# A change to a kernel

A Trainium2 kernel in raw Bass. Each change is traced through the code before it is run; then its result is given, and at the end why.

## The inputs

The reference program's inputs, by name, type and shape:

~~~text
L0_attn_x: float32 [4, 1024, 128]
L0_attn_ln_gamma: float32 [128]
L0_attn_ln_beta: float32 [128]
L0_attn_w_qkv: float32 [128, 3072]
L0_attn_w_out: float32 [1024, 128]
L0_attn_b_out: float32 [128]
L0_ffn_w_gate: float32 [352, 128]
L0_ffn_w_up: float32 [352, 128]
L0_ffn_w_down: float32 [128, 352]
~~~

## The kernel

This version passes the check below.

~~~python
from contextlib import ExitStack
import numpy as np
import concourse.bass as bass
from concourse import mybir
F32 = mybir.dt.float32
F32R = mybir.dt.float32r
I32 = mybir.dt.int32
ALU = mybir.AluOpType
ACT = mybir.ActivationFunctionType
AX = mybir.AxisListType
PART = 128
BATCH, TOKENS, D = 4, 1024, 128
HEADS, HD = 16, 64
INNER = HEADS * HD
FFN = 352
BLOCK = 16
EPS = 1e-5
SCALE = HD ** -0.5
TILES = BATCH * TOKENS // PART
TPB = TOKENS // PART
PPB = HEADS // 2
PAIRS = BATCH * PPB
JT = TOKENS // PART
CH = 512
RING = 4
KSL = [(0, 128), (128, 128), (256, FFN - 256)]
GT = 4
GROUPS = TILES // GT
ROUND_C = 1.5 * 2.0 ** 22
TIES_DOWN = 1.0 - 2.0 ** -22
EXPONENT = 0x7F800000
RSQRT_SEED = 0x5F3759DF
def wait(engine, semaphore, value):
    if not isinstance(value, int) or value > 0:
        engine.wait_ge(semaphore, value)
def waits(engine, *pairs):
    values = [address(engine, value) for _, value in pairs]
    for (semaphore, _), value in zip(pairs, values):
        wait(engine, semaphore, value)
def address(engine, value):
    if isinstance(value, int):
        return value
    value = engine.snap(value)
    engine.compute_val(value)
    return value
def block_program(nc, ctx, x_d, gamma_d, beta_d, wqkv_d, wout_d, bout_d, wg_d, wu_d, wd_d,
                  cos_d, sin_d, ident_d, sums_d, recips_d, out_d):
    def sb(name, shape, dt=F32):
        return ctx.enter_context(nc.sbuf_tensor(name, shape, dt))
    def sem(name):
        return ctx.enter_context(nc.semaphore(name))
    resid = sb("resid", [PART, TILES, D])
    xnT = sb("xnT", [PART, TILES * PART])
    cos = sb("cos", [PART, TOKENS])
    sin = sb("sin", [PART, TOKENS])
    ident = sb("ident", [PART, PART])
    ones_r = sb("ones_r", [PART, PART], F32R)
    ones = sb("ones", [PART, HD])
    gamma = sb("gamma", [PART, 1])
    beta = sb("beta", [PART, 1])
    bout = sb("bout", [PART, D])
    xbT = sb("xbT", [PART, 2, TOKENS])
    wqkv = sb("wqkv", [PART, 2, 3, PART])
    wout = sb("wout", [PART, D])
    kq = sb("kq", [PART, 4, TOKENS])
    raw, swp = [kq[:, 1], kq[:, 3]], [kq[:, 0], kq[:, 2]]
    stack1 = sb("stack1", [PART, 2, 2, 2, TOKENS], F32R)
    stack2 = sb("stack2", [PART, 2, 2, 2, TOKENS], F32R)
    v = sb("v", [PART, 2, JT, PART])
    negmax2 = sb("negmax2", [PART, 2, TPB, 2])
    negmax = sb("negmax", [PART, 2, TPB])
    diag = sb("diag", [PART, 2, 2, GT, PART], F32R)
    probs = sb("probs", [PART, RING, 2, TOKENS])
    psum_keys = sb("psum_keys", [PART, 2, TOKENS])
    oT = sb("oT", [PART, TOKENS])
    rsum = sb("rsum", [PART, TOKENS])
    spread = sb("spread", [PART, 2 * TOKENS // PART])
    stats = sb("stats", [PART, TPB, 6])
    mv = sb("mv", [PART, 2, TPB])
    small = sb("small", [PART, 8, 8])
    amax = sb("amax", [PART, 96])
    qscale = sb("qscale", [PART, 96])
    qrecip = sb("qrecip", [PART, 96])
    wgT = sb("wgT", [PART, FFN])
    wuT = sb("wuT", [PART, FFN])
    wdT = sb("wdT", [PART, 3, D])
    pool0 = probs[:, 0].rearrange("p a n -> p (a n)")
    pool1 = probs[:, 1].rearrange("p a n -> p (a n)")
    pool2 = probs[:, 2].rearrange("p a n -> p (a n)")
    pool3 = probs[:, 3].rearrange("p a n -> p (a n)")
    st = [ctx.enter_context(nc.psum_tensor(f"st{i}", [PART, CH], F32)) for i in range(4)]
    po = [ctx.enter_context(nc.psum_tensor(f"po{i}", [PART, CH], F32)) for i in range(2)]
    ms = [ctx.enter_context(nc.psum_tensor(f"ms{i}", [PART, CH], F32)) for i in range(2)]
    consts_in, x_in, ffw_in = sem("consts_in"), sem("x_in"), sem("ffw_in")
    step = sem("step")
    const_done, k2_ones = sem("const_done"), sem("k2_ones")
    bias_added = sem("bias_added")
    xn_done, xnT_ps, xnT_done = sem("xn_done"), sem("xnT_ps"), sem("xnT_done")
    wq_done, wT_ps, wT_done = sem("wq_done"), sem("wT_ps"), sem("wT_done")
    pair_in, wout_in = [sem("even_pair_in"), sem("odd_pair_in")], sem("wout_in")
    kq_ps, kq_raw, swap_in = sem("kq_ps"), sem("kq_raw"), sem("swap_in")
    v_ps, v_ready = sem("v_ps"), sem("v_ready")
    rotated, hi_done = sem("rotated"), sem("hi_done")
    k_lo_done, q_lo_done = sem("k_lo_done"), sem("q_lo_done")
    stack1_in, stack2_in = [sem("stack1a_in"), sem("stack1b_in")], sem("stack2_in")
    max_ps, max_done = sem("max_ps"), sem("max_done")
    diag_done, nm_ps, negm_ready = sem("diag_done"), sem("nm_ps"), sem("negm_ready")
    st_ps, exp_done, pv_ps, key_sum = sem("st_ps"), sem("exp_done"), sem("pv_ps"), sem("key_sum")
    sum_ps, sum_copied, recip_done = sem("sum_ps"), sem("sum_copied"), sem("recip_done")
    sums_out, sums_in, recips_out, recips_in = (sem(n) for n in ("sums_out", "sums_in", "recips_out", "recips_in"))
    o_copied = sem("o_copied")
    norm_done, op_ps, acc_done = sem("norm_done"), sem("op_ps"), sem("acc_done")
    yq_done, yT_ps, yT_done = sem("yq_done"), sem("yT_ps"), sem("yT_done")
    gu_ps, eg_done, h_done = sem("gu_ps"), sem("eg_done"), sem("h_done")
    hq_done, hT_ps, hT_done = sem("hq_done"), sem("hT_ps"), sem("hT_done")
    down_ps, y_done, stored = sem("down_ps"), sem("y_done"), sem("stored")
    LOOP_FROM, LOOP_TO = 1, PAIRS // 2 - 1
    UNITS = {
        (0, 0): "V0", (0, 1): "V1", (0, 3): "M0 M1", (1, 0): "M2 M3", (1, 1): "M4", (1, 2): "M5 K0",
        (1, 3): "K1", (2, 0): "M6 M7", (2, 1): "K2", (2, 2): "K3 M8", (2, 3): "M9", (3, 0): "S0 S1",
        (3, 1): "M10", (3, 2): "M11 M12", (3, 3): "M13", (4, 0): "M14 M15", (4, 1): "M16", (4, 2): "M17",
        (4, 3): "B0 B1", (5, 0): "M18 M19", (5, 1): "M20", (5, 2): "M21 M22", (5, 3): "M23",
        (6, 0): "O0", (6, 1): "O1", (6, 2): "M24 M25", (6, 3): "M26", (7, 0): "M27 M28", (7, 1): "M29",
        (7, 2): "M30 M31"}
    HI_AT = [(4, 0), (5, 2)]
    BEFORE = ((-2, 0), (-1, 1), (0, 0), (1, 1))
    AFTER = ((PAIRS - 2, 0), (PAIRS - 1, 1), (PAIRS, 0))
    def over_pairs(engine, pair):
        for P, par in BEFORE:
            pair(P, par)
        with engine.Fori(LOOP_FROM, LOOP_TO) as i:
            pair(2 * i, 0)
            pair(2 * i + 1, 1)
        for P, par in AFTER:
            pair(P, par)
    def parts(P):
        return tuple(not isinstance(P, int) or 0 <= P + d < PAIRS for d in (0, 1, 2, -1))
    block = ctx.enter_context(nc.Block())
    @block.sync
    def _(sp):
        for tile, src in ((ident, ident_d), (cos, cos_d), (sin, sin_d)):
            sp.dma_start(tile[:, :], src).then_inc(consts_in, 16)
        sp.dma_start(gamma[:, :], gamma_d.rearrange("(d a) -> d a", a=1)).then_inc(consts_in, 16)
        sp.dma_start(beta[:, :], beta_d.rearrange("(d a) -> d a", a=1)).then_inc(consts_in, 16)
        sp.dma_start(bout[:, :], bout_d.partition_broadcast(PART)).then_inc(consts_in, 16)
        sp.dma_start(resid[:, :, :], x_d.rearrange("b (t p) d -> p (b t) d", p=PART)).then_inc(x_in, 16)
        wait(sp, const_done, 1)
        for m, w in enumerate((wg_d, wu_d)):
            for c, (k0, kn) in enumerate(KSL):
                sp.dma_start(pool0[0:kn, (3 * m + c) * D:(3 * m + c + 1) * D],
                             w[k0:k0 + kn, :]).then_inc(ffw_in, 16)
        sp.dma_start(pool0[:, 6 * D:6 * D + FFN], wd_d).then_inc(ffw_in, 16)
        def load_pair(X, xpar, before):
            batch_at = address(sp, ((X // PPB) % BATCH) * TOKENS)
            w_at = address(sp, (X % PPB) * PART)
            wait(sp, v_ps, 2 * before + 2)
            sp.dma_start(xbT[:, xpar, :], xnT[:, bass.ds(batch_at, TOKENS)]).then_inc(pair_in[xpar], 16)
            sp.dma_start(wqkv[:, xpar, :, :],
                         wqkv_d.rearrange("d (s c) -> d s c", s=3)[:, :, bass.ds(w_at, PART)])\
              .then_inc(pair_in[xpar], 16)
        def pair(P, par):
            has_p, has_n, has_l, has_f = parts(P)
            N, L, npar = P + 1, P + 2, 1 - par
            if has_n:
                waits(sp, (k_lo_done, N + 1), (q_lo_done, N + 1), (st_ps, 32 * P))
                for a in range(2):
                    head = kq[HD * a:HD * a + HD]
                    for rows, slots in ((slice(0, HD), slice(0, 4, 2)), (slice(HD, PART), slice(1, 3))):
                        sp.dma_start(stack1[rows, npar, a].bitcast(F32), head[:, slots]).then_inc(stack1_in[a], 16)
                for a in range(2):
                    head = kq[HD * a:HD * a + HD]
                    sp.dma_start(stack2[0:HD, npar, a].bitcast(F32), head[:, 0:4:3]).then_inc(stack2_in, 16)
            if has_l and not (isinstance(P, int) and P + 3 >= PAIRS):
                load_pair(P + 3, npar, N)
            if has_l:
                wait(sp, kq_raw, 4 * L + 4)
                for a in range(4):
                    b = a ^ 1
                    sp.dma_start(kq[32 * a:32 * a + 32, 0:4:2, :], kq[32 * b:32 * b + 32, 1:4:2, :])\
                      .then_inc(swap_in, 16)
            if has_f:
                F = P - 1
                wait(sp, sum_copied, 2 * F + 2)
                sp.dma_start(sums_d, rsum[0:PART:HD, :]).then_inc(sums_out, 16)
                wait(sp, sums_out, 16 * F + 16)
                sp.dma_start(spread[:, :], sums_d.rearrange("a (p j) -> (a p) j", j=16)).then_inc(sums_in, 16)
                wait(sp, recip_done, F + 1)
                sp.dma_start(recips_d.rearrange("a (p j) -> (a p) j", j=16), spread[:, :]).then_inc(recips_out, 16)
                wait(sp, recips_out, 16 * F + 16)
                for a in range(2):
                    sp.dma_start(rsum[HD * a:HD * a + HD, :], recips_d[a, :].partition_broadcast(HD))\
                      .then_inc(recips_in, 16)
            if has_p:
                wo_at = address(sp, (P % PPB) * PART)
                wait(sp, op_ps, 2 * P)
                sp.dma_start(wout[:, :], wout_d[bass.ds(wo_at, PART), :]).then_inc(wout_in, 16)
        sp.wait_ge(xnT_done, 2 * BATCH)
        load_pair(0, 0, -2)
        over_pairs(sp, pair)
        with sp.Fori(0, GROUPS) as g:
            tile_at = address(sp, g * GT)
            sp.wait_ge(y_done, GT * g + GT)
            sp.dma_start(out_d[bass.ds(tile_at, GT), :, :].rearrange("t p d -> p t d"),
                         resid[:, bass.ds(tile_at, GT), :]).then_inc(stored, 16)
        sp.wait_ge(stored, 16 * GROUPS)
    @block.gpsimd
    def _(pool):
        nc.gpsimd.memset(ones[:, :], 1.0)
        nc.gpsimd.memset(ones_r[:, :].bitcast(F32), 1.0)
        nc.gpsimd.memset(pool0[:, :], 0.0).then_inc(const_done, 1)
        pool.wait_ge(x_in, 16)
        pool.wait_ge(consts_in, 96)
        with pool.Fori(0, BATCH) as b:
            pool.wait_ge(xn_done, 2 * b + 2)
            t = resid[:, bass.ds(b * TPB, TPB), :]
            nc.gpsimd.tensor_tensor(t, t, bout[:, :].unsqueeze(1).broadcast_to([PART, TPB, D]), ALU.add)\
              .then_inc(bias_added, 1)
        adds = 2 * (JT - 1)
        LO_AT = 3
        def add_tile(P, jt):
            wait(pool, exp_done, 32 * P + 4 * jt + 4)
            if jt == 1:
                wait(pool, sum_ps, 2 * P)
            for a in range(2):
                first = probs[:, 0, a, :] if jt == 1 else psum_keys[:, a, :]
                if jt > 1:
                    pool.wait_ge(key_sum, adds * P + 2 * (jt - 2) + a + 1)
                nc.gpsimd.tensor_tensor(psum_keys[:, a, :], first, probs[:, jt % RING, a, :], ALU.add)\
                  .then_inc(key_sum, 1)
        def pair(P, par):
            has_p, has_n, has_l, has_f = parts(P)
            for jt in range(1, JT):
                if has_p:
                    add_tile(P, jt)
                if has_l and jt == LO_AT:
                    wait(pool, hi_done, 2 * (P + 2) + 1)
                    nc.gpsimd.tensor_tensor(raw[0], raw[0], swp[0], ALU.subtract).then_inc(k_lo_done, 1)
        over_pairs(pool, pair)
    @block.scalar
    def _(act):
        act.wait_ge(consts_in, 96)
        with act.Fori(0, BATCH) as b:
            for c in range(2):
                act.wait_ge(xnT_ps, 2 * b + c + 1)
                nc.scalar.activation(xnT[:, bass.ds(b * TOKENS + c * CH, CH)], ms[c][:, :], ACT.Identity,
                                     bias=beta[:, 0:1], scale=gamma[:, 0:1]).then_inc(xnT_done, 1)
        for m, wT in enumerate((wgT, wuT)):
            act.wait_ge(wT_ps, m + 1)
            nc.scalar.activation(wT[:, :], st[m][:, 0:FFN], ACT.Copy).then_inc(wT_done, 1)
        act.wait_ge(wT_ps, 3)
        nc.scalar.activation(wdT[:, :, :].rearrange("p c d -> p (c d)")[:, 0:256], st[2][:, 0:256], ACT.Copy).then_inc(wT_done, 1)
        kn = KSL[2][1]
        nc.scalar.activation(wdT[0:kn, 2, :], st[2][0:kn, 256:384], ACT.Copy).then_inc(wT_done, 1)
        def exp(P, par, jt, g):
            a, c = g // 2, g % 2
            wait(act, st_ps, 32 * P + 4 * jt + g + 1)
            if g == 0:
                wait(act, pv_ps, JT * P + jt - RING + 1)
                if jt >= RING:
                    wait(act, key_sum, 14 * P + 2 * max(jt - RING, 1))
                else:
                    wait(act, key_sum, 14 * (P - 1) + 2 * (jt + RING))
            nc.scalar.activation(probs[:, jt % RING, a, bass.ts(c, CH)], st[g][:, :], ACT.Exp,
                                 scale=SCALE).then_inc(exp_done, 1)
        def kq_evac(L, u):
            s, c = u // 2, u % 2
            wait(act, kq_ps, 4 * L + u + 1)
            if u == 0:
                for semaphore in (*stack1_in, stack2_in):
                    wait(act, semaphore, 32 * L)
            nc.scalar.activation(raw[s][:, bass.ts(c, CH)], ms[u % 2][:, :], ACT.Copy).then_inc(kq_raw, 1)
        def v_evac(N, npar, h):
            wait(act, v_ps, 2 * N + h + 1)
            if h == 0:
                wait(act, pv_ps, JT * (N - 1))
            nc.scalar.activation(v[:, npar, 4 * h:4 * h + 4, :],
                                 ms[h][:, :].rearrange("p (t d) -> p t d", t=4), ACT.Copy).then_inc(v_ready, 1)
        def hi(N, s):
            wait(act, rotated, 2 * N + s + 1)
            nc.scalar.activation(swp[s].bitcast(F32R), raw[s], ACT.Copy).then_inc(hi_done, 1)
        def sum_copy(F, c):
            wait(act, sum_ps, 2 * F + c + 1)
            wait(act, norm_done, 2 * (F - 1) + c + 1)
            nc.scalar.activation(rsum[:, bass.ts(c, CH)], ms[c][:, :], ACT.Copy).then_inc(sum_copied, 1)
        def negm_copy(N, npar, u):
            a, c = u // 2, u % 2
            wait(act, nm_ps, 4 * N + u + 1)
            if u == 0:
                wait(act, st_ps, 32 * (N - 1))
            nc.scalar.activation(stack2[HD:PART, npar, a, 1, bass.ts(c, CH)], ms[u % 2][HD:PART, :],
                                 ACT.Copy).then_inc(negm_ready, 1)
        def pair(P, par):
            has_p, has_n, has_l, has_f = parts(P)
            N, L, F, npar = P + 1, P + 2, P - 1, 1 - par
            if has_f:
                for c in range(2):
                    wait(act, pv_ps, JT * (F + 1))
                    if c == 0:
                        wait(act, op_ps, 2 * F)
                    nc.scalar.activation(oT[:, bass.ts(c, CH)], po[c][:, :], ACT.Copy).then_inc(o_copied, 1)
            for jt in range(JT):
                for g in range(4):
                    if has_p:
                        exp(P, par, jt, g)
                    for unit in UNITS.get((jt, g), "").split():
                        kind, u = unit[0], int(unit[1:])
                        if kind == "V" and has_n:
                            v_evac(N, npar, u)
                        if kind == "S" and has_f:
                            sum_copy(F, u)
                        if kind == "K" and has_l:
                            kq_evac(L, u)
                        if kind == "B" and has_n:
                            negm_copy(N, npar, u)
                    if has_l and (jt, g) in HI_AT:
                        hi(L, HI_AT.index((jt, g)))
            if has_n:
                negm_copy(N, npar, 2)
                negm_copy(N, npar, 3)
        over_pairs(act, pair)
        with act.Fori(0, GROUPS) as g:
            act.wait_ge(yT_ps, g + 1)
            nc.scalar.activation(pool1[:, 0:GT * PART], ms[0][:, :], ACT.Copy).then_inc(yT_done, 1)
            for t in range(GT):
                act.wait_ge(gu_ps, GT * g + t + 1)
                nc.scalar.activation(pool2[:, t * FFN:(t + 1) * FFN], st[2 * (t % 2)][:, 0:FFN], ACT.Exp,
                                     scale=-1.0).then_inc(eg_done, 1)
            for t in range(GT):
                act.wait_ge(hT_ps, GT * g + t + 1)
                nc.scalar.activation(pool3[:, t * 384:t * 384 + 256], po[t % 2][:, 0:256],
                                     ACT.Copy)
                nc.scalar.activation(pool3[0:kn, t * 384 + 256:t * 384 + 384], po[t % 2][0:kn, 256:384],
                                     ACT.Copy).then_inc(hT_done, 1)
    @block.vector
    def _(dve):
        chain = [0, None]
        def link(ins):
            ins.then_inc(step, 1)
            chain[0] += 1
            dve.wait_ge(step, chain[0] if chain[1] is None else chain[1] + chain[0])
        def loop(n, per, body):
            base = chain[0]
            with dve.Fori(0, n) as i:
                chain[0], chain[1] = base, i * per
                body(i)
            assert chain[0] - base == per, chain[0] - base
            chain[0], chain[1] = base + n * per, None
        def rsqrt(y, t, a):
            link(nc.vector.tensor_scalar(y.bitcast(I32), t.bitcast(I32), 1, None, ALU.logical_shift_right))
            link(nc.vector.tensor_scalar(y.bitcast(I32), y.bitcast(I32), -1.0, float(RSQRT_SEED),
                                         ALU.mult, ALU.add))
            for _ in range(3):
                link(nc.vector.scalar_tensor_tensor(a, y, -0.5, y, ALU.mult, ALU.mult))
                link(nc.vector.tensor_tensor(a, a, t, ALU.mult))
                link(nc.vector.scalar_tensor_tensor(y, a, 1.5, y, ALU.add, ALU.mult))
        def mean_and_rstd(t0, n, twice):
            for t in range(n):
                nc.vector.bn_stats(stats[:, t, :], resid[:, t0 + t, :] if isinstance(t0, int)
                                   else resid[:, bass.ds(t0 + t, 1), :].rearrange("p a d -> p (a d)"))\
                  .then_inc(step, 1)
                chain[0] += 1
            dve.wait_ge(step, chain[0] if chain[1] is None else chain[1] + chain[0])
            me, se, mo, so = (stats[:, 0:n, i] for i in (1, 2, 4, 5))
            mean, dev = mv[:, 0, 0:n], small[:, 4, 0:n]
            link(nc.vector.tensor_tensor(mean, me, mo, ALU.add))
            link(nc.vector.tensor_scalar(mean, mean, 0.5, None, ALU.mult))
            link(nc.vector.tensor_tensor(dev, me, mo, ALU.subtract))
            link(nc.vector.scalar_tensor_tensor(dev, dev, 0.25, dev, ALU.mult, ALU.mult))
            link(nc.vector.tensor_tensor(mv[:, 1, 0:n], se, so, ALU.add))
            link(nc.vector.scalar_tensor_tensor(mv[:, 1, 0:n], mv[:, 1, 0:n], 1.0 / D, dev, ALU.mult, ALU.add))
            var = mv[:, 1, 0:n]
            t, a, r, s = (small[:, i, 0:n] for i in range(4))
            link(nc.vector.tensor_scalar(t, var, EPS, None, ALU.add))
            rsqrt(r, t, a)
            if twice:
                link(nc.vector.tensor_tensor(a, r, r, ALU.mult))
                link(nc.vector.tensor_tensor(t, a, var, ALU.mult))
                link(nc.vector.tensor_scalar(t, t, EPS, None, ALU.add))
                rsqrt(s, t, a)
                link(nc.vector.tensor_tensor(r, r, s, ALU.mult))
            return r
        def quantise(x, out, work, blocks):
            am, sc, rs = (b[:, 0:blocks] for b in (amax, qscale, qrecip))
            def bc(s):
                return s.unsqueeze(2).broadcast_to([PART, blocks, BLOCK])
            def blocked(y):
                return y.rearrange("p (b k) -> p b k", k=BLOCK)
            link(nc.vector.tensor_reduce(am, blocked(x), AX.X, ALU.max, apply_absolute_value=True))
            link(nc.vector.tensor_scalar(sc, am, 1.0 / 6.0, 1e-12, ALU.mult, ALU.max))
            link(nc.vector.reciprocal(rs, sc))
            link(nc.vector.tensor_scalar(rs, rs, TIES_DOWN, None, ALU.mult))
            link(nc.vector.tensor_tensor(blocked(out), blocked(x), bc(rs), ALU.mult))
            link(nc.vector.tensor_scalar(work.bitcast(I32), out.bitcast(I32), EXPONENT, None, ALU.bitwise_and))
            link(nc.vector.tensor_scalar(work, work, 1.0, ROUND_C, ALU.max, ALU.mult))
            link(nc.vector.tensor_tensor(out, out, work, ALU.add))
            link(nc.vector.tensor_tensor(out, out, work, ALU.subtract))
            return nc.vector.tensor_tensor(blocked(out), blocked(out), bc(sc), ALU.mult)
        link(nc.vector.memset(stack2[HD:PART, :, :, 0].bitcast(F32), 0.0))
        nc.vector.memset(stack2[HD:HD + 1, :, :, 0].bitcast(F32), 1.0).then_inc(k2_ones, 1)
        dve.wait_ge(x_in, 16)
        xn = pool3[:, 0:TOKENS].rearrange("p (t d) -> p t d", d=D)
        per = TPB + 6 + 1 + 11 + 3 + 11 + 1 + 6
        chain_base = chain[0]
        with dve.Fori(0, BATCH) as b:
            chain[0], chain[1] = chain_base, b * per
            r = mean_and_rstd(b * TPB, TPB, True)
            for h in range(2):
                for t in range(4 * h, 4 * h + 4):
                    ins = nc.vector.tensor_scalar(xn[:, t, :],
                                                  resid[:, bass.ds(b * TPB + t, 1), :].rearrange("p a d -> p (a d)"),
                                                  mv[:, 0, t:t + 1], r[:, t:t + 1], ALU.subtract, ALU.mult)
                    if t % 4 < 3:
                        ins.then_inc(step, 1)
                        chain[0] += 1
                    else:
                        ins.then_inc(xn_done, 1)
            dve.wait_ge(step, chain[1] + chain[0])
            dve.wait_ge(xn_done, 2 * b + 2)
            dve.wait_ge(xnT_ps, 2 * b + 2)
        assert chain[0] - chain_base == per, chain[0] - chain_base
        chain[0], chain[1] = chain_base + BATCH * per, None
        dve.wait_ge(ffw_in, 16 * 7)
        quantise(pool0[:, 0:6 * D], pool1[:, 0:6 * D], pool2[:, 0:6 * D], 6 * D // BLOCK).then_inc(wq_done, 1)
        dve.wait_ge(wq_done, 1)
        quantise(pool0[:, 6 * D:6 * D + FFN], pool1[:, 6 * D:6 * D + FFN], pool2[:, 0:FFN],
                 FFN // BLOCK).then_inc(wq_done, 1)
        dve.wait_ge(wT_ps, 3)
        dve.wait_ge(consts_in, 96)
        def mark(ins):
            ins.then_inc(step, 1)
            chain[0] += 1
            return chain[0] if chain[1] is None else chain[1] + chain[0]
        def row_maxima(N, a, units):
            for u in units:
                t, half = (u % 16) // 2, u % 2
                dve.wait_ge(max_ps, 32 * N + u + 1)
                nc.vector.tensor_reduce(negmax2[:, a, t, half:half + 1], ms[u % 2][:, :], AX.X, ALU.max,
                                        negate=True).then_inc(max_done, 1)
        def diagonals(N, a):
            dve.wait_ge(max_done, 32 * N + 16 * a + 16)
            link(nc.vector.tensor_tensor(negmax[:, a, :], negmax2[:, a, :, 0], negmax2[:, a, :, 1], ALU.min))
            for c in range(2):
                wait(dve, nm_ps, 4 * N + 2 * a + c - 3)
                nc.vector.tensor_tensor(diag[:, a, c, :, :],
                                        ident[:, :].unsqueeze(1).broadcast_to([PART, GT, PART]),
                                        negmax[:, a, 4 * c:4 * c + 4].unsqueeze(2).broadcast_to([PART, GT, PART]),
                                        ALU.mult).then_inc(diag_done, 1)
        def pair(P, par):
            has_p, has_n, has_l, has_f = parts(P)
            N, L, F, npar = P + 1, P + 2, P - 1, 1 - par
            def maxima(first, last):
                if has_n:
                    row_maxima(N, first // 16, range(first, last + 1))
            def rope_cos(s):
                if has_l:
                    dve.wait_ge(swap_in, 64 * L + 64)
                    return mark(nc.vector.tensor_tensor(raw[s], raw[s], cos[:, :], ALU.mult))
            def rope_sin(s):
                if has_l:
                    return mark(nc.vector.tensor_tensor(swp[s], swp[s], sin[:, :], ALU.mult))
            def rope_add(s, products):
                if has_l:
                    dve.wait_ge(step, products)
                    nc.vector.tensor_tensor(raw[s], raw[s], swp[s], ALU.add).then_inc(rotated, 1)
            def reciprocals():
                if has_f:
                    dve.wait_ge(sums_in, 16 * F + 16)
                    nc.vector.reciprocal(spread[:, :], spread[:, :]).then_inc(recip_done, 1)
            def normalise(c):
                if has_f:
                    dve.wait_ge(recips_in, 32 * F + 32)
                    dve.wait_ge(o_copied, 2 * F + c + 1)
                    o = oT[:, bass.ts(c, CH)]
                    nc.vector.tensor_tensor(o, o, rsum[:, bass.ts(c, CH)], ALU.mult).then_inc(norm_done, 1)
            def accumulate(h):
                if has_f:
                    if isinstance(P, int) and P == 1:
                        dve.wait_ge(bias_added, BATCH)
                    else:
                        wait(dve, acc_done, 2 * F)
                    dve.wait_ge(op_ps, 2 * F + h + 1)
                    t = resid[:, bass.ds((F // PPB) * TPB + 4 * h, 4), :]
                    nc.vector.tensor_tensor(t, ms[h][:, :].rearrange("p (t d) -> p t d", t=4), t, ALU.add)\
                      .then_inc(acc_done, 1)
            maxima(0, 9)
            rope_cos(0)
            maxima(10, 11)
            products = rope_sin(0)
            maxima(12, 13)
            rope_add(0, products)
            maxima(14, 15)
            if has_n:
                diagonals(N, 0)
            reciprocals()
            rope_cos(1)
            maxima(16, 17)
            products = rope_sin(1)
            maxima(18, 19)
            rope_add(1, products)
            maxima(20, 21)
            normalise(0)
            normalise(1)
            maxima(22, 23)
            accumulate(0)
            accumulate(1)
            maxima(24, 29)
            if has_l:
                dve.wait_ge(hi_done, 2 * L + 2)
                nc.vector.tensor_tensor(raw[1], raw[1], swp[1], ALU.subtract).then_inc(q_lo_done, 1)
            maxima(30, 31)
            if has_n:
                diagonals(N, 1)
        STEPS = 6
        for P, par in BEFORE:
            pair(P, par)
        base = chain[0]
        with dve.Fori(LOOP_FROM, LOOP_TO) as i:
            chain[0], chain[1] = base, (i - LOOP_FROM) * (2 * STEPS)
            pair(2 * i, 0)
            pair(2 * i + 1, 1)
        assert chain[0] - base == 2 * STEPS
        chain[0], chain[1] = base + (LOOP_TO - LOOP_FROM) * 2 * STEPS, None
        for P, par in AFTER:
            pair(P, par)
        dve.wait_ge(acc_done, 2 * PAIRS)
        dve.wait_ge(exp_done, 32 * PAIRS)
        dve.wait_ge(key_sum, 14 * PAIRS)
        dve.wait_ge(pv_ps, JT * PAIRS)
        y, yq, work = pool0[:, 0:GT * D], pool0[:, GT * D:2 * GT * D], pool0[:, 2 * GT * D:3 * GT * D]
        eg = pool2[:, 0:GT * FFN]
        h = kq[:, 0:2].rearrange("p s n -> p (s n)")[:, 0:GT * FFN]
        hq = kq[:, 2:4].rearrange("p s n -> p (s n)")[:, 0:GT * FFN]
        per = GT + 6 + 1 + 11 + GT + 9 + GT * 3 + 9
        base = chain[0]
        with dve.Fori(0, GROUPS) as g:
            chain[0], chain[1] = base, g * per
            r = mean_and_rstd(g * GT, GT, False)
            for t in range(GT):
                nc.vector.tensor_scalar(y[:, t * D:(t + 1) * D],
                                        resid[:, bass.ds(g * GT + t, 1), :].rearrange("p a d -> p (a d)"),
                                        mv[:, 0, t:t + 1], r[:, t:t + 1], ALU.subtract, ALU.mult).then_inc(step, 1)
                chain[0] += 1
            dve.wait_ge(step, chain[1] + chain[0])
            quantise(y, yq, work, GT * D // BLOCK).then_inc(yq_done, 1)
            dve.wait_ge(yq_done, g + 1)
            for t in range(GT):
                e = eg[:, t * FFN:(t + 1) * FFN]
                hh = h[:, t * FFN:(t + 1) * FFN]
                dve.wait_ge(eg_done, GT * g + t + 1)
                link(nc.vector.tensor_scalar(e, e, 1.0, None, ALU.add))
                link(nc.vector.reciprocal(e, e))
                link(nc.vector.tensor_tensor(hh, st[2 * (t % 2)][:, 0:FFN], e, ALU.mult))
                nc.vector.tensor_tensor(hh, st[2 * (t % 2) + 1][:, 0:FFN], hh, ALU.mult).then_inc(h_done, 1)
            dve.wait_ge(h_done, GT * g + GT)
            quantise(h, hq, eg, GT * FFN // BLOCK).then_inc(hq_done, 1)
            for t in range(GT):
                dve.wait_ge(down_ps, GT * g + t + 1)
                x1 = resid[:, bass.ds(g * GT + t, 1), :].rearrange("p a d -> p (a d)")
                nc.vector.tensor_tensor(x1, ms[1][:, (t % 4) * D:(t % 4 + 1) * D], x1, ALU.add)\
                  .then_inc(y_done, 1)
            dve.wait_ge(hq_done, g + 1)
        assert chain[0] - base == per, chain[0] - base
    @block.tensor
    def _(pe):
        mm = nc.tensor.matmul
        pe.wait_ge(consts_in, 96)
        pe.wait_ge(const_done, 1)
        pe.wait_ge(k2_ones, 1)
        xn = pool3[:, 0:TOKENS].rearrange("p (t d) -> p t d", d=D)
        with pe.Fori(0, BATCH) as b:
            for c in range(2):
                pe.wait_ge(xn_done, 2 * b + c + 1)
                for t in range(4):
                    last = nc.tensor.transpose(ms[c][:, t * PART:(t + 1) * PART], xn[:, 4 * c + t, :], ident[:, :])
                last.then_inc(xnT_ps, 1)
            pe.wait_ge(xnT_done, 2 * b + 2)
        pe.wait_ge(wq_done, 2)
        for m in range(2):
            for c, (k0, kn) in enumerate(KSL):
                last = nc.tensor.transpose(st[m][:, k0:k0 + kn], pool1[0:kn, (3 * m + c) * D:(3 * m + c + 1) * D],
                                           ident[0:kn, 0:kn])
            last.then_inc(wT_ps, 1)
        for c, (k0, kn) in enumerate(KSL):
            last = nc.tensor.transpose(st[2][0:kn, c * D:(c + 1) * D], pool1[:, 6 * D + k0:6 * D + k0 + kn],
                                       ident[:, :])
        last.then_inc(wT_ps, 1)
        pe.wait_ge(wT_done, 4)
        def scores(P, par, jt, g):
            a, c = g // 2, g % 2
            if jt == 0:
                if g == 0:
                    wait(pe, stack2_in, 32 * (P + 1))
                wait(pe, negm_ready, 4 * P + g + 1)
            wait(pe, exp_done, 32 * P + 4 * jt + g - 3)
            mm(st[g][:, :], stack1[:, par, a, 0, bass.ts(jt, PART)], stack1[:, par, a, 1, bass.ts(c, CH)],
               start=True, stop=False)
            mm(st[g][:, :], stack2[:, par, a, 0, bass.ts(jt, PART)], stack2[:, par, a, 1, bass.ts(c, CH)],
               start=False, stop=True)\
                .then_inc(st_ps, 1)
        def times_v(P, par, jt, c):
            if c == 0:
                wait(pe, exp_done, 32 * P + 4 * jt + 4)
            if jt == 0 and c == 0:
                wait(pe, v_ready, 2 * P + 2)
                wait(pe, o_copied, 2 * P)
            for a in range(2):
                last = mm(po[c][HD * a:HD * a + HD, :], v[:, par, jt, HD * a:HD * a + HD],
                          probs[:, jt % RING, a, bass.ts(c, CH)], start=(jt == 0), stop=(jt == JT - 1))
            if c == 1:
                last.then_inc(pv_ps, 1)
        def project_v(P, npar, h):
            N = P + 1
            if isinstance(N, int) and N == 0:
                wait(pe, kq_raw, 3 + h)
            wait(pe, negm_ready, 4 * P + 3 + h)
            if h == 0:
                wait(pe, pair_in[npar], 32 * (N // 2 + 1))
            for t in range(4):
                last = mm(ms[h][:, t * PART:(t + 1) * PART], xbT[:, npar, bass.ts(4 * h + t, PART)],
                          wqkv[:, npar, 2, :], start=True, stop=True)
            last.then_inc(v_ps, 1)
        def max_scores(P, npar, u):
            has_p, has_n, has_l, has_f = parts(P)
            N, L, F = P + 1, P + 2, P - 1
            a, t, half = u // 16, (u % 16) // 2, u % 2
            if u in (0, 1):
                wait(pe, v_ready, 2 * N + half + 1)
            elif u in (6, 7) and has_l:
                wait(pe, kq_raw, 4 * L + half + 1)
            elif u in (8, 9) and has_l:
                wait(pe, kq_raw, 4 * L + half + 3)
            elif u in (10, 11) and has_f:
                wait(pe, sum_copied, 2 * F + half + 1)
            elif u in (18, 19):
                wait(pe, negm_ready, 4 * N + half + 1)
            elif u in (24, 25) and has_f:
                wait(pe, acc_done, 2 * F + half + 1)
            else:
                wait(pe, max_done, 32 * N + u - 1)
            if u % 16 == 0:
                wait(pe, stack1_in[a], 32 * (N + 1))
            mm(ms[half][:, :], stack1[:, npar, a, 1, bass.ts(t, PART)], stack1[:, npar, a, 0, bass.ts(half, CH)],
               start=True, stop=True).then_inc(max_ps, 1)
        def project_kq(P, par, u):
            has_n, L = parts(P)[1], P + 2
            s, c = u // 2, u % 2
            if has_n:
                wait(pe, max_done, 32 * (P + 1) + 5 + u)
            elif u >= 2:
                wait(pe, kq_raw, 4 * L + u - 1)
            if u == 0:
                wait(pe, pair_in[par], 32 * (L // 2 + 1))
            mm(ms[c][:, :], wqkv[:, par, 1 - s, :], xbT[:, par, bass.ts(c, CH)], start=True, stop=True)\
                .then_inc(kq_ps, 1)
        def softmax_sums(P, c):
            has_p, has_n, has_l, has_f = parts(P)
            F = P - 1
            if has_n:
                wait(pe, max_done, 32 * (P + 1) + 9 + c)
            elif has_p:
                wait(pe, negm_ready, 4 * P + 3 + c)
            else:
                wait(pe, acc_done, 2 * (F - 1) + c + 1)
            if c == 0:
                pe.wait_ge(key_sum, 14 * (F + 1))
            for a in range(2):
                last = mm(ms[c][HD * a:HD * a + HD, :], ones[:, :], psum_keys[:, a, bass.ts(c, CH)],
                          start=True, stop=True)
            last.then_inc(sum_ps, 1)
        def output_projection(P, h):
            F = P - 1
            if parts(P)[1]:
                wait(pe, max_done, 32 * (P + 1) + 23 + h)
            if h == 0:
                wait(pe, norm_done, 2 * F + 2)
                wait(pe, wout_in, 16 * (F + 1))
            for t in range(4):
                last = mm(ms[h][:, t * D:(t + 1) * D], oT[:, bass.ts(4 * h + t, PART)], wout[:, :],
                          start=True, stop=True)
            last.then_inc(op_ps, 1)
        def max_broadcast(N, u):
            a, c = u // 2, u % 2
            pe.wait_ge(max_done, 32 * N + (17, 31)[a] + c)
            pe.wait_ge(diag_done, 4 * N + u + 1)
            mm(ms[c][:, :], ones_r[:, :], diag[:, a, c, :, :].rearrange("p t q -> p (t q)"), start=True, stop=True)\
                .then_inc(nm_ps, 1)
        def pair(P, par):
            has_p, has_n, has_l, has_f = parts(P)
            N, npar = P + 1, 1 - par
            for jt in range(JT):
                for g in range(4):
                    if has_p:
                        scores(P, par, jt, g)
                    if has_p and jt > 0 and g % 2:
                        times_v(P, par, jt - 1, g // 2)
                    for unit in UNITS.get((jt, g), "").split():
                        kind, u = unit[0], int(unit[1:])
                        if kind == "V" and has_n:
                            project_v(P, npar, u)
                        if kind == "M" and has_n:
                            max_scores(P, npar, u)
                        if kind == "S" and has_f:
                            softmax_sums(P, u)
                        if kind == "K" and has_l:
                            project_kq(P, par, u)
                        if kind == "B" and has_n:
                            max_broadcast(N, u)
                        if kind == "O" and has_f:
                            output_projection(P, u)
            for c in range(2):
                if has_p:
                    times_v(P, par, JT - 1, c)
                if has_n:
                    max_broadcast(N, 2 + c)
        over_pairs(pe, pair)
        pe.wait_ge(acc_done, 2 * PAIRS)
        y = pool0[:, GT * D:2 * GT * D]
        hq = kq[:, 2:4].rearrange("p s n -> p (s n)")[:, 0:GT * FFN]
        with pe.Fori(0, GROUPS) as g:
            pe.wait_ge(yq_done, g + 1)
            for t in range(GT):
                last = nc.tensor.transpose(ms[0][:, t * PART:(t + 1) * PART], y[:, t * D:(t + 1) * D], ident[:, :])
            last.then_inc(yT_ps, 1)
            pe.wait_ge(yT_done, g + 1)
            for t in range(GT):
                if t >= 2:
                    pe.wait_ge(h_done, GT * g + t - 1)
                mm(st[2 * (t % 2)][:, 0:FFN], pool1[:, t * PART:(t + 1) * PART], wgT[:, :], start=True, stop=True)
                mm(st[2 * (t % 2) + 1][:, 0:FFN], pool1[:, t * PART:(t + 1) * PART], wuT[:, :], start=True, stop=True)\
                    .then_inc(gu_ps, 1)
            pe.wait_ge(hq_done, g + 1)
            def transpose_h(t):
                for c, (k0, kn) in enumerate(KSL):
                    last = nc.tensor.transpose(po[t % 2][0:kn, c * PART:(c + 1) * PART],
                                               hq[:, t * FFN + k0:t * FFN + k0 + kn], ident[:, :])
                last.then_inc(hT_ps, 1)
            transpose_h(0)
            transpose_h(1)
            for t in range(GT):
                pe.wait_ge(hT_done, GT * g + t + 1)
                for c, (k0, kn) in enumerate(KSL):
                    last = mm(ms[1][:, t * D:(t + 1) * D],
                              pool3[0:kn, t * 384 + c * PART:t * 384 + (c + 1) * PART], wdT[0:kn, c, :],
                              start=(c == 0), stop=(c == 2))
                last.then_inc(down_ps, 1)
                pe.wait_ge(y_done, GT * g + t + 1)
                if t + 2 < GT:
                    transpose_h(t + 2)
_INS = ['L0_attn_x', 'L0_attn_ln_gamma', 'L0_attn_ln_beta', 'L0_attn_w_qkv', 'L0_attn_w_out',
        'L0_attn_b_out', 'L0_ffn_w_gate', 'L0_ffn_w_up', 'L0_ffn_w_down']
def rope_tables():
    inv = (1.0 / np.float32(10000.0) ** (np.arange(0, HD, 2, dtype=np.float32) / np.float32(HD))).astype(np.float32)
    ang = np.arange(TOKENS, dtype=np.float32)[None, :] * inv[:, None]
    c, s = np.cos(ang).astype(np.float32), np.sin(ang).astype(np.float32)
    return np.concatenate([c, c, c, c]), np.concatenate([-s, s, -s, s])
def kernel(**inputs):
    import numpy as _np
    import concourse.bacc as _bacc
    from concourse import mybir as _mybir
    from concourse.bass_utils import run_bass_kernel_spmd as _run
    nc = _bacc.Bacc("TRN2", target_bir_lowering=False, num_devices=1)
    arrays, args = {}, []
    for name in _INS:
        a = _np.ascontiguousarray(inputs[name])
        arrays[f"in_{name}_dram"] = a
        args.append(nc.dram_tensor(f"in_{name}_dram", a.shape, _mybir.dt.from_np(a.dtype), kind="ExternalInput").ap())
    cos, sin = rope_tables()
    for name, a in (("cos", cos), ("sin", sin), ("ident", _np.eye(PART, dtype=_np.float32))):
        arrays[f"in_{name}_dram"] = _np.ascontiguousarray(a)
        args.append(nc.dram_tensor(f"in_{name}_dram", a.shape, _mybir.dt.float32, kind="ExternalInput").ap())
    for name in ("sums", "recips"):
        args.append(nc.dram_tensor(name, (2, TOKENS), _mybir.dt.float32, kind="Internal").ap())
    out = nc.dram_tensor("out_0_dram", (TILES, PART, D), _mybir.dt.float32, kind="ExternalOutput").ap()
    with ExitStack() as ctx:
        block_program(nc, ctx, *args, out)
    r = _run(nc, [arrays], core_ids=[0])
    return r.results[0]["out_0_dram"].reshape(BATCH, TOKENS, D)
~~~

## The check

Each version is built for the chip and then run in the instruction-level simulator with its race detector on. The run must end, and the outputs must be finite and agree with the reference within bounds. A version can fail by a data race, a semaphore race, a deadlock, NaN or inf, wrong values, a read of memory that it has not written, or a refusal by the build. The simulator fills memory that was never written with NaN and refuses most reads of bytes that still belong to an earlier tile.

## Change 1, to the kernel above

~~~diff
--- before.py
+++ after.py
@@ -116,9 +116,9 @@
     down_ps, y_done, stored = sem("down_ps"), sem("y_done"), sem("stored")
     LOOP_FROM, LOOP_TO = 1, PAIRS // 2 - 1
     UNITS = {
-        (0, 0): "V0", (0, 1): "V1", (0, 3): "M0 M1", (1, 0): "M2 M3", (1, 1): "M4", (1, 2): "M5 K0",
-        (1, 3): "K1", (2, 0): "M6 M7", (2, 1): "K2", (2, 2): "K3 M8", (2, 3): "M9", (3, 0): "S0 S1",
-        (3, 1): "M10", (3, 2): "M11 M12", (3, 3): "M13", (4, 0): "M14 M15", (4, 1): "M16", (4, 2): "M17",
+        (0, 0): "V0", (0, 1): "V1", (0, 3): "M0 M1", (1, 0): "M2 M3", (1, 1): "M4", (1, 2): "M5 S0",
+        (1, 3): "S1 K0", (2, 0): "K1 M6", (2, 1): "M7", (2, 2): "K2 K3", (2, 3): "M8", (3, 0): "M9 M10",
+        (3, 1): "M11", (3, 2): "M12 M13", (3, 3): "M14", (4, 0): "M15 M16", (4, 1): "M17", (4, 2): "",
         (4, 3): "B0 B1", (5, 0): "M18 M19", (5, 1): "M20", (5, 2): "M21 M22", (5, 3): "M23",
         (6, 0): "O0", (6, 1): "O1", (6, 2): "M24 M25", (6, 3): "M26", (7, 0): "M27 M28", (7, 1): "M29",
         (7, 2): "M30 M31"}
@@ -160,7 +160,7 @@
               .then_inc(pair_in[xpar], 16)
         def pair(P, par):
             has_p, has_n, has_l, has_f = parts(P)
-            N, L, npar = P + 1, P + 2, 1 - par
+            N, L, F, npar = P + 1, P + 2, P - 1, 1 - par
             if has_n:
                 waits(sp, (k_lo_done, N + 1), (q_lo_done, N + 1), (st_ps, 32 * P))
                 for a in range(2):
@@ -172,6 +172,11 @@
                     sp.dma_start(stack2[0:HD, npar, a].bitcast(F32), head[:, 0:4:3]).then_inc(stack2_in, 16)
             if has_l and not (isinstance(P, int) and P + 3 >= PAIRS):
                 load_pair(P + 3, npar, N)
+            if has_f:
+                wait(sp, sum_copied, 2 * F + 2)
+                sp.dma_start(sums_d, rsum[0:PART:HD, :]).then_inc(sums_out, 16)
+                wait(sp, sums_out, 16 * F + 16)
+                sp.dma_start(spread[:, :], sums_d.rearrange("a (p j) -> (a p) j", j=16)).then_inc(sums_in, 16)
             if has_l:
                 wait(sp, kq_raw, 4 * L + 4)
                 for a in range(4):
@@ -179,11 +184,6 @@
                     sp.dma_start(kq[32 * a:32 * a + 32, 0:4:2, :], kq[32 * b:32 * b + 32, 1:4:2, :])\
                       .then_inc(swap_in, 16)
             if has_f:
-                F = P - 1
-                wait(sp, sum_copied, 2 * F + 2)
-                sp.dma_start(sums_d, rsum[0:PART:HD, :]).then_inc(sums_out, 16)
-                wait(sp, sums_out, 16 * F + 16)
-                sp.dma_start(spread[:, :], sums_d.rearrange("a (p j) -> (a p) j", j=16)).then_inc(sums_in, 16)
                 wait(sp, recip_done, F + 1)
                 sp.dma_start(recips_d.rearrange("a (p j) -> (a p) j", j=16), spread[:, :]).then_inc(recips_out, 16)
                 wait(sp, recips_out, 16 * F + 16)
@@ -627,10 +627,10 @@
                 wait(pe, v_ready, 2 * N + half + 1)
             elif u in (6, 7) and has_l:
                 wait(pe, kq_raw, 4 * L + half + 1)
+            elif u in (6, 7) and has_f:
+                wait(pe, sum_copied, 2 * F + half + 1)
             elif u in (8, 9) and has_l:
                 wait(pe, kq_raw, 4 * L + half + 3)
-            elif u in (10, 11) and has_f:
-                wait(pe, sum_copied, 2 * F + half + 1)
             elif u in (18, 19):
                 wait(pe, negm_ready, 4 * N + half + 1)
             elif u in (24, 25) and has_f:
@@ -642,9 +642,12 @@
             mm(ms[half][:, :], stack1[:, npar, a, 1, bass.ts(t, PART)], stack1[:, npar, a, 0, bass.ts(half, CH)],
                start=True, stop=True).then_inc(max_ps, 1)
         def project_kq(P, par, u):
-            has_n, L = parts(P)[1], P + 2
+            has_p, has_n, has_l, has_f = parts(P)
+            L = P + 2
             s, c = u // 2, u % 2
-            if has_n:
+            if u < 2 and has_f:
+                wait(pe, sum_copied, 2 * (P - 1) + c + 1)
+            elif has_n:
                 wait(pe, max_done, 32 * (P + 1) + 5 + u)
             elif u >= 2:
                 wait(pe, kq_raw, 4 * L + u - 1)
@@ -656,7 +659,7 @@
             has_p, has_n, has_l, has_f = parts(P)
             F = P - 1
             if has_n:
-                wait(pe, max_done, 32 * (P + 1) + 9 + c)
+                wait(pe, max_done, 32 * (P + 1) + 5 + c)
             elif has_p:
                 wait(pe, negm_ready, 4 * P + 3 + c)
             else:
~~~

### Trace

1. Hunks in order.
 (a) `UNITS`: slots for S0, S1, K0–K3 and M6–M17 move. They touch PSUM banks `ms[0]` and `ms[1]`, `rsum` and `kq`.
 (b) sync `pair`: `F` is defined at the top.
 (c) The sums DMAs (`rsum`→`sums_d`→`spread`; `sum_copied`, `sums_out`, `sums_in`) now come before the swap DMAs.
 (d) Their old place is removed; the recips part stays.
 (e) `max_scores`: the `sum_copied` wait moves from u 10, 11 to u 6, 7, only when `has_l` is false.
 (f) `project_kq`: u<2 with `has_f` waits on `sum_copied`.
 (g) `softmax_sums`: the `max_done` offset goes from 9 to 5.

2. Is every unit still present once, in order? The PE sequence is V0 V1 M0–M5 S0 S1 K0 K1 M6 M7 K2 K3 M8–M17 B0 B1 M18 and on. M0–M31 each appear once. `(4, 2): ""` splits to nothing. Banks alternate 0, 1 through the whole sequence, so each unit must wait for the reader of the unit two places before it.

3. Bank handover, middle trip P=10 (N=11, L=12, F=9; max_done base 352).
 S0 waits `max_done` 357, so M0–M4 are read; M4 was the last in `ms[0]`. S1 waits 358, which is M5 in `ms[1]`.
 K0 waits `sum_copied` 2*9+1=19, the copy of S0; K1 waits 20.
 M6 waits `kq_raw` 49, the evacuation of K0; M7 waits 50.
 K2 waits `max_done` 352+7, so M6 is read; K3 waits 352+8, M7.
 M8 and M9 wait `kq_raw` 51 and 52.
 M10 falls to the else branch: `max_done` 352+9, M8 read. M11 waits for M9.
 B0 waits 352+17, M16; B1 waits 352+18, M17.
 Every bank handover has its own wait.

4. Edge trips.
 P=-2 (L=0, no n, no f): K0 and K1 take no bank wait, but PE has passed `xnT_done` 2*BATCH, the last reader of `ms`. K2 and K3 wait `kq_raw` 1 and 2.
 P=-1 and P=0: `has_f` is false, so K0 and K1 use `max_done` 32N+5 and +6, which are M4 and M5.
 P=1 is the first with S: F=0, `sum_copied` 1 and 2.
 P=30: no `has_l`. M6 and M7 wait `sum_copied` 2*29+1 and +2, and M8 falls to `max_done` 32*31+7, M6. M10 waits on M8.
 P=31: no n. S0 waits `negm_ready` 127, the copy of the previous broadcast in `ms[0]`; S1 waits 128. O0 waits `norm_done`, which follows the sums.
 P=32: S0 waits `acc_done` 61, the read of the previous projection.
 The edges agree.

5. Does the order on the scalar queue match PE's? The queue processes the same table. At (1,2) it runs exp(1,2) then `sum_copy(F,0)`; at (1,3) exp(1,3), sum_copy 1, K0; at (2,0) exp, K1; at (2,2) exp, K2, K3.
 PE's K0 at (1,3) needs sum_copy 0, which precedes it. PE's K1 at (2,0) needs sum_copy 1, which ScalarE issues ahead of its own K0 evacuation.
 M6 in (2,0) needs the K0 evacuation, which precedes exp(2,0) on ScalarE; that exp's scores are already issued. M7 at (2,1) needs the K1 evacuation, after exp(2,0) only. K3 at (2,2) needs M7 read; vector runs `maxima(0, 9)` with no foreign wait inside. No cycle here.

6. Can S0 at the earlier slot starve on `key_sum`? It waits 14*(F+1)=14P, the last add of pair F. `add_tile(F, 7)` waits `exp_done` 32F+32, all exps of F, issued before any exp of P. The pool's `hi_done` wait in pair F is met by ScalarE at (4,0) of that pair. Conversely `add_tile(P, 1)` waits `sum_ps` 2P before overwriting `psum_keys`, so the earlier S only frees it sooner.

7. `rsum` is now overwritten earlier. `sum_copy` waits `norm_done` 2(F-1)+c+1, the last reader of that column half, and normalise itself waited `recips_in` 32(F-1)+32, so the broadcast DMAs of F-1 have landed. At P=10, c=0 that is 17. Vector does it in pair 9 and PE's S0 already needs maxima of pair 10's section, which come later on vector. No cycle and no unordered write.

8. Sync order, P=10: stack DMAs, load_pair, wait `sum_copied` 20, sums DMA, wait `sums_out` 160, spread DMA, then `kq_raw` 52 and swaps, then `recip_done` 10.
 Does `sum_copied` depend on the swap of L=12? S0 needs M4, which needs `stack1_in` (issued first in this pair), so not.
 Does the swap arrive before vector needs it? `rope_cos(0)` waits `swap_in` 64*13 after M9; the sync queue needs only `kq_raw` 52 and the sums, both ahead of M9's needs. M10 to M12 then resume. `reciprocals()` comes after M15 and its `sums_in` DMA is already issued. The only direct wait of sync on vector's work in this pair's section, `recip_done`, follows the swaps.

9. DMA buffer reuse. `sums_d` is rewritten for F after the queue passed `recip_done` F in the previous pair; that increment followed `sums_in` of F-1, so the earlier read of `sums_d` is complete. `spread` is rewritten after `sums_out`; its older reader, the recips DMA of F-1, was waited by `wait(sp, recips_out, 16 * F + 16)` in the earlier pair. `recips_d` is rewritten after `recip_done` F+1, past vector's wait on `recips_in` of F-1. Each DMA order rests on a full completion count, as the Trainium skill's DMA page requires.

10. `kq` reuse: K0's evacuation is later than before and still waits `stack1_in` and `stack2_in` 32L, the DMAs that read the previous contents. The swap waits all four evacuations. `load_pair(P + 3)` keeps its wait on `v_ps` and writes the parity of N, not of L, so moved K units read the untouched half.

11. Later stalls: hi(L,0) at (4,0) needs `rotated` after M13, now issued by PE at (3,2); M13 needs M11 read. hi(L,1) at (5,2) needs M18 and M19 at (5,0), with B0 and B1 at (4,3) copied by ScalarE there. `diagonals(N, 0)` needs M15, at (4,0). M16 in that slot needs `max_done` 32N+15, met when M14 is read. All precede their waiters.

12. `F` in sync is `P - 1` for an int or loop expression, as on other engines. No new operand, buffer or opcode appears. `step` counts on vector are unchanged, so the assertion of 12 stands.

13. Weighing: no open fault. The riskiest new access is K0 writing `ms[0]` right after S0; it is closed by `wait(pe, sum_copied, 2 * (P - 1) + c + 1)`, and in pair 30 by the new M6 branch. The sync reorder runs with the new S-before-K order. The forecast is a pass.

Verdict before the run: it passes the check (chance of passing: 94 in 100).

### Result

The version passed the check.

## Why change 1 passed

A near version failed with a data race:

~~~text
PsumBankConflict: PSUM bank conflict (core 0): Activation READ(ms0) and the earlier PE WRITE(ms0) both use PSUM bank 6, partitions 0-31, and nothing orders them: the earlier instruction is PE instruction #4802 and engine Activation is only synchronized with PE instructions through #4793.
Prior Instruction I-4769 :  PE Matmult wait:S[max_done]>=997 out=[dt.float32@ms0_set:[[512, 128], [1, 512]]] in=[dt.float32r@stack1_set+4096:[[8192, 128], [1, 512]], dt.float32r@stack1_set+5504:[[8192, 128], [1, 128]]] start_tensor_calc=True stop_tensor_calc=True tile_size=(128, 128) tile_position=(0, 0)  update:S[max_ps]++1
[cut]
~~~

From that version to this one:

~~~diff
--- before.py
+++ after.py
@@ -628,4 +628,6 @@
             elif u in (6, 7) and has_l:
                 wait(pe, kq_raw, 4 * L + half + 1)
+            elif u in (6, 7) and has_f:
+                wait(pe, sum_copied, 2 * F + half + 1)
             elif u in (8, 9) and has_l:
                 wait(pe, kq_raw, 4 * L + half + 3)
~~~

The easiest place to break is pair P=30, where `has_n` and `has_f` hold but `has_l` does not. S0 and S1 now sit between M5 and M6, and K0 and K1 do not run, so M6 is the next matmul into `ms[0]` after S0. Its `kq_raw` branch needs `has_l`. The added branch makes it execute `wait(pe, sum_copied, 2 * F + half + 1)`, which is 59 for M6 and 60 for M7 (F=29): ScalarE has copied the sums out before PE overwrites them.

The near version lacks that branch. There M6 falls to `wait(pe, max_done, 32 * N + u - 1)`, which is 32*31+5 = 997, the value in the message. That count only shows that M4 was read, a condition S0 itself had already met. PE may then write `ms0` while ScalarE reads it. The reader is likely `sum_copy(29, 0)`; the message names only an Activation read of `ms0`.

The message supplies the failed ordering. The PSUM page says any two engines on one bank and quadrant must be kept apart. In other pairs with sums and maxima, P=1 to 29, `has_l` holds: K0 waits for the sum copy and M6 for K0's evacuation. The old order had its `sum_copied` wait at M10 and M11.

The trace in hindsight. The forecast was right. Step 4 decided it: "M6 and M7 wait `sum_copied` 2*29+1 and +2" is the very wait whose absence broke the near version, and step 13 names "in pair 30 by the new M6 branch". Step 3 gives the matching handovers for the middle pair. Step 1(a) overstates only in that M6, K3, M12 and M15 keep their slots, (2, 0), (2, 2), (3, 2) and (4, 0), while the order of units around them changes. The pass settles, for the simulator's run, the deadlock doubts of steps 5, 6, 8 and 11 and the reuse doubts of steps 7, 9 and 10; it settles nothing about a chip, which was not run. No step rested on left-out lines.

To carry over. When units sharing a PSUM bank are reordered, recompute for each edge pair, where some kinds of unit drop out, which unit last used the bank, and check that the next writer waits for that unit's reader.
